# Attention query tiles taken in a configurable order, with the cross-engine event schedule and its consumers re-indexed

A Trainium2 kernel in raw Bass, reviewed for correctness before it was run.

## The reference

~~~python
import numpy as np
import jax
import jax.numpy as jnp
def _softmax(x, axis=-1):
    return jax.nn.softmax(x, axis=axis)
def _gelu(x):
    return jax.nn.gelu(x, approximate=True)
def _silu(x):
    return jax.nn.silu(x)
def _sigmoid(x):
    return jax.nn.sigmoid(x)
def _layernorm(x, axis=-1, eps=1e-05):
    m = jnp.mean(x, axis=axis, keepdims=True)
    v = jnp.var(x, axis=axis, keepdims=True)
    return (x - m) / jnp.sqrt(v + eps)
def _scatter_add(tgt, idx, src, axis=0):
    return tgt.at[idx].add(src)
def _segment_sum(src, seg, n):
    return jax.ops.segment_sum(src, seg, n)
kernel_name = 'mk_macaron_d1_jaxref_r8_3c3bdf'
def setup_inputs(seed: int=0):
    np.random.seed(seed)
    _w = jnp.asarray
    def _L0_attn_setup():
        import jax, jax.numpy as jnp
        import numpy as np
        EMBED_DIM = 256
        NUM_HEADS = 32
        NUM_KV_HEADS = 8
        HEAD_DIM = EMBED_DIM // NUM_HEADS
        KV_REPEAT = NUM_HEADS // NUM_KV_HEADS
        ROPE_BASE = 10000.0
        def rotate_half(x):
            x_even = x[..., ::2]
            x_odd = x[..., 1::2]
            return jnp.stack((-x_odd, x_even), axis=-1).reshape(x.shape)
        def rope_cos_sin(seq_len, dtype, start_pos=0):
            inv_freq = 1.0 / ROPE_BASE ** (jnp.arange(0, HEAD_DIM, 2, dtype=jnp.float32) / HEAD_DIM)
            pos = jnp.arange(start_pos, start_pos + seq_len, dtype=jnp.float32)
            freqs = jnp.outer(pos, inv_freq)
            cos = jnp.repeat(jnp.cos(freqs), 2, axis=-1).astype(dtype)
            sin = jnp.repeat(jnp.sin(freqs), 2, axis=-1).astype(dtype)
            return (cos[None, None], sin[None, None])
        key = jax.random.key(seed)
        ks = jax.random.split(key, 5)
        s = 0.02
        x = jax.random.normal(ks[0], (2, 256, EMBED_DIM), dtype=jnp.float32)
        Wq = jax.random.normal(ks[1], (EMBED_DIM, EMBED_DIM), dtype=jnp.float32) * s
        Wk = jax.random.normal(ks[2], (EMBED_DIM, NUM_KV_HEADS * HEAD_DIM), dtype=jnp.float32) * s
        Wv = jax.random.normal(ks[3], (EMBED_DIM, NUM_KV_HEADS * HEAD_DIM), dtype=jnp.float32) * s
        Wo = jax.random.normal(ks[4], (EMBED_DIM, EMBED_DIM), dtype=jnp.float32) * s
        return {'x': x, 'Wq': Wq, 'bq': jnp.zeros((EMBED_DIM,), jnp.float32), 'Wk': Wk, 'bk': jnp.zeros((NUM_KV_HEADS * HEAD_DIM,), jnp.float32), 'Wv': Wv, 'bv': jnp.zeros((NUM_KV_HEADS * HEAD_DIM,), jnp.float32), 'Wo': Wo, 'bo': jnp.zeros((EMBED_DIM,), jnp.float32)}
    _L0_attn_in = _L0_attn_setup()
    def _L0_ffn_setup():
        import jax, jax.numpy as jnp
        import numpy as np
        TOP_K = 4
        def _silu_and_mul(gu):
            g, u = jnp.split(gu, 2, axis=-1)
            return jax.nn.silu(g) * u
        key = jax.random.key(seed)
        ks = jax.random.split(key, 7)
        H, E, I, Is = (256, 16, 176, 704)
        s = 0.02
        return {'hidden_states': jax.random.normal(ks[0], (4, 128, H), dtype=jnp.float32), 'gate_w': jax.random.normal(ks[1], (E, H), dtype=jnp.float32) * s, 'sgate_w': jax.random.normal(ks[2], (1, H), dtype=jnp.float32) * s, 'w13': jax.random.normal(ks[3], (E, 2 * I, H), dtype=jnp.float32) * s, 'w2': jax.random.normal(ks[4], (E, H, I), dtype=jnp.float32) * s, 'shared_gate_up_w': jax.random.normal(ks[5], (2 * Is, H), dtype=jnp.float32) * s, 'shared_down_w': jax.random.normal(ks[6], (H, Is), dtype=jnp.float32) * s}
    _L0_ffn_in = _L0_ffn_setup()
    _d = {'L0_attn_x': _L0_attn_in['x'], 'L0_attn_Wq': _L0_attn_in['Wq'], 'L0_attn_bq': _L0_attn_in['bq'], 'L0_attn_Wk': _L0_attn_in['Wk'], 'L0_attn_bk': _L0_attn_in['bk'], 'L0_attn_Wv': _L0_attn_in['Wv'], 'L0_attn_bv': _L0_attn_in['bv'], 'L0_attn_Wo': _L0_attn_in['Wo'], 'L0_attn_bo': _L0_attn_in['bo'], 'L0_ffn_gate_w': _L0_ffn_in['gate_w'], 'L0_ffn_sgate_w': _L0_ffn_in['sgate_w'], 'L0_ffn_w13': _L0_ffn_in['w13'], 'L0_ffn_w2': _L0_ffn_in['w2'], 'L0_ffn_shared_gate_up_w': _L0_ffn_in['shared_gate_up_w'], 'L0_ffn_shared_down_w': _L0_ffn_in['shared_down_w']}
    _x0 = _d['L0_attn_x']
    _d['L0_attn_x'] = jax.random.normal(jax.random.fold_in(jax.random.key(seed), 1), (1, 1024, 256), dtype=_x0.dtype)
    del _x0
    return _d
def reference(L0_attn_x, L0_attn_Wq, L0_attn_bq, L0_attn_Wk, L0_attn_bk, L0_attn_Wv, L0_attn_bv, L0_attn_Wo, L0_attn_bo, L0_ffn_gate_w, L0_ffn_sgate_w, L0_ffn_w13, L0_ffn_w2, L0_ffn_shared_gate_up_w, L0_ffn_shared_down_w):
    def _L0_attn_ref(x, Wq, bq, Wk, bk, Wv, bv, Wo, bo):
        import jax, jax.numpy as jnp
        import numpy as np
        EMBED_DIM = 256
        NUM_HEADS = 32
        NUM_KV_HEADS = 8
        HEAD_DIM = EMBED_DIM // NUM_HEADS
        KV_REPEAT = NUM_HEADS // NUM_KV_HEADS
        ROPE_BASE = 10000.0
        def rotate_half(x):
            x_even = x[..., ::2]
            x_odd = x[..., 1::2]
            return jnp.stack((-x_odd, x_even), axis=-1).reshape(x.shape)
        def rope_cos_sin(seq_len, dtype, start_pos=0):
            inv_freq = 1.0 / ROPE_BASE ** (jnp.arange(0, HEAD_DIM, 2, dtype=jnp.float32) / HEAD_DIM)
            pos = jnp.arange(start_pos, start_pos + seq_len, dtype=jnp.float32)
            freqs = jnp.outer(pos, inv_freq)
            cos = jnp.repeat(jnp.cos(freqs), 2, axis=-1).astype(dtype)
            sin = jnp.repeat(jnp.sin(freqs), 2, axis=-1).astype(dtype)
            return (cos[None, None], sin[None, None])
        B, T, C = x.shape
        q = (x @ Wq + bq).reshape(B, T, NUM_HEADS, HEAD_DIM).transpose(0, 2, 1, 3)
        k = (x @ Wk + bk).reshape(B, T, NUM_KV_HEADS, HEAD_DIM).transpose(0, 2, 1, 3)
        v = (x @ Wv + bv).reshape(B, T, NUM_KV_HEADS, HEAD_DIM).transpose(0, 2, 1, 3)
        cos, sin = rope_cos_sin(T, q.dtype, start_pos=0)
        q = q * cos + rotate_half(q) * sin
        k = k * cos + rotate_half(k) * sin
        k_rep = jnp.repeat(k, KV_REPEAT, axis=1)
        v_rep = jnp.repeat(v, KV_REPEAT, axis=1)
        scale = np.sqrt(HEAD_DIM).astype(np.float32)
        scores = jnp.einsum('bhqd,bhkd->bhqk', q, k_rep) / scale
        qpos = jnp.arange(T)[:, None]
        kpos = jnp.arange(T)[None, :]
        scores = jnp.where((kpos > qpos)[None, None], -jnp.inf, scores)
        attn = jax.nn.softmax(scores, axis=-1)
        out = jnp.einsum('bhqk,bhkd->bhqd', attn, v_rep)
        out = out.transpose(0, 2, 1, 3).reshape(B, T, C)
        return out @ Wo + bo
    def _L0_ffn_ref(hidden_states, gate_w, sgate_w, w13, w2, shared_gate_up_w, shared_down_w):
        import jax, jax.numpy as jnp
        import numpy as np
        TOP_K = 4
        def _silu_and_mul(gu):
            g, u = jnp.split(gu, 2, axis=-1)
            return jax.nn.silu(g) * u
        B, S, H = hidden_states.shape
        x = hidden_states.reshape(-1, H)
        E = gate_w.shape[0]
        shared = _silu_and_mul(x @ shared_gate_up_w.T) @ shared_down_w.T
        shared = shared * jax.nn.sigmoid(x @ sgate_w.T)
        router_logits = x @ gate_w.T
        routing_weights = jax.nn.softmax(router_logits.astype(jnp.float32), axis=-1)
        topk_w, topk_ids = jax.lax.top_k(routing_weights, TOP_K)
        def body(acc, ew):
            w13_e, w2_e, e = ew
            coef = jnp.sum(jnp.where(topk_ids == e, topk_w, 0.0), axis=-1)
            h = _silu_and_mul(x @ w13_e.T)
            acc = acc + (h @ w2_e.T).astype(jnp.float32) * coef[:, None]
            return (acc, None)
        init = jnp.zeros((x.shape[0], H), dtype=jnp.float32)
        sparse_out, _ = jax.lax.scan(body, init, (w13, w2, jnp.arange(E)))
        out = shared + sparse_out.astype(x.dtype)
        return out.reshape(B, S, H)
    x = L0_attn_x
    x = x + 0.5 * _L0_ffn_ref(_layernorm(x, axis=-1), L0_ffn_gate_w, L0_ffn_sgate_w, L0_ffn_w13, L0_ffn_w2, L0_ffn_shared_gate_up_w, L0_ffn_shared_down_w)
    x = x + _L0_attn_ref(_layernorm(x, axis=-1), L0_attn_Wq, L0_attn_bq, L0_attn_Wk, L0_attn_bk, L0_attn_Wv, L0_attn_bv, L0_attn_Wo, L0_attn_bo)
    x = x + 0.5 * _L0_ffn_ref(_layernorm(x, axis=-1), L0_ffn_gate_w, L0_ffn_sgate_w, L0_ffn_w13, L0_ffn_w2, L0_ffn_shared_gate_up_w, L0_ffn_shared_down_w)
    return x
_drawn_inputs = setup_inputs
def setup_inputs(seed=0):
    import zlib
    import numpy as np
    out = dict(_drawn_inputs(seed))
    spreads = {'L0_attn_bq': (0.0, 0.8),
     'L0_attn_bk': (0.0, 0.8),
     'L0_attn_bv': (0.0, 0.281),
     'L0_attn_bo': (0.0, 0.1)}
    factors = {'L0_attn_Wq': 8.0,
     'L0_attn_Wk': 8.0,
     'L0_attn_Wv': 5.797,
     'L0_ffn_gate_w': 8.0,
     'L0_ffn_sgate_w': 8.0,
     'L0_ffn_w13': 8.0,
     'L0_ffn_w2': 8.0,
     'L0_ffn_shared_gate_up_w': 4.028,
     'L0_ffn_shared_down_w': 4.031}
    for name, (base, spread) in spreads.items():
        noise = np.random.default_rng([zlib.crc32(name.encode()), seed]).standard_normal(out[name].shape)
        drawn = base * np.exp(spread * noise) if base else spread * noise
        out[name] = jnp.asarray(drawn.astype(out[name].dtype))
    for name, factor in factors.items():
        out[name] = (out[name] * factor).astype(out[name].dtype)
    return out
~~~

## The kernel before

This version passed the check below.

Parts that the change does not touch are left out, as marked.

~~~python
import concourse.bass as bass
from concourse import mybir
from contextlib import ExitStack
F32, F16, BF16 = mybir.dt.float32, mybir.dt.float16, mybir.dt.bfloat16
ALU, ACT, AX = mybir.AluOpType, mybir.ActivationFunctionType, mybir.AxisListType
P = 128
T, D = 1024, 256
TT = T // P
KC = D // P
NE, FE, FS = 16, 176, 704
TOPK = 4
FEXP = NE * FE
MX = FEXP // P
MT = -(-(FEXP + FS) // P)
WC = 3 * D
NG = NE + 1
NC = 2
CH = T // NC
TPC = TT // NC
NH, NKV, HD = 32, 8, 8
GQ = NH // NKV
QW, KW = NH * HD, NKV * HD
QKV = QW + 2 * KW
ROW = 32
GLO = P // ROW
GHI = NKV // GLO
EPS = 1e-5
WS = 64.0
NEG = -1.0e30
SCALE = HD ** -0.5
RING = 3
RINGED = ("pj", "kx", "q1", "m", "q2", "f1", "f2b", "f3")
def coefficient_spans():
    spans = []
    for m in range(MT):
        f0 = m * P
        if m < MX:
            e = f0 // FE
            cut = min(P, (e + 1) * FE - f0)
            nxt = e + 1
        else:
            e, cut, nxt = NE, P, NE
        if cut == P:
            cut, nxt = P // 2, e
        spans.append([(m, 0, cut, e), (m, cut, P - cut, nxt)])
    return spans
def attention_schedule():
    PE, DVE, ACTE, POOL = range(4)
    streams = [[], [], [], []]
    for t in range(TT):
        streams[1] += [("pj", t), ("sp", t), ("kx", t)]
    k = 0
    for t in range(TT):
        streams[0].append(("q1", t))
        for h in range(NH):
            for kc in range(t // 4 + 1):
                streams[0].append(("m", k, t, h, kc))
                k += 1
        streams[0] += [("mx", t), ("q2", t)]
    n, last = 0, None
    for t in range(TT):
        for g in range(GHI):
            for kt in range(t + 1):
                streams[3] += [("st", n, pair, 2 * t + g, g, kt, t) for pair in range(2)]
                if last:
                    streams[3].append(("pv",) + last)
                    if last[3] == last[4]:
                        streams[3].append(("o", last[1]))
                last = (n, 2 * t + g, g, kt, t)
                n += 1
        streams[2] += [("f1", 2 * t), ("f1", 2 * t + 1), ("f2a", t), ("f2b", t), ("f3", t)]
    streams[3] += [("pv",) + last, ("o", last[1])]
    def work(e):
        kind, t = e[0], e[1]
        if kind == "pj":
            return [(PE, 1.0), (DVE, 0.8), (POOL, 3.0)], [("sp", t - 2)]
        if kind == "sp":
            return [(ACTE, 0.9), (DVE, 0.7)], [("pj", t)]
        if kind == "kx":
            return [(PE, 0.15), (ACTE, 1.1)], [("sp", t)]
        if kind == "q1":
            return [(PE, 0.5), (ACTE, 1.0)], [("kx", t)]
        if kind == "m":
            cols = min(4, e[2] + 1 - 4 * e[4]) * P
            return [(PE, 0.06 + cols / 2400), (DVE, 0.07 + cols / 960)], [("q1", e[2])]
        if kind == "mx":
            return [(DVE, 0.6)], []
        if kind == "q2":
            return [(PE, 0.5), (ACTE, 1.0)], [("mx", t), ("last_st", t - 2)]
        if kind == "st":
            diag = e[5] == e[6]
            return [(PE, 0.9 if diag else 0.45), (ACTE, 0.95)], [("q2", e[6]), ("st", e[1] - 1, e[2])]
        if kind == "pv":
            return [(PE, 1.4)], [("st", t, 1), ("o", e[2] - 1)]
        if kind == "o":
            return [(ACTE, 0.55)], [("last_pv", t), ("f1", t - 2)]
        if kind == "f1":
            return [(PE, 0.5), (DVE, 0.9)], [("o", t), ("f2a", t // 2 - 1)]
        if kind == "f2a":
            return [(ACTE, 0.3), (DVE, 0.4)], [("f1", 2 * t + 1)]
        if kind == "f2b":
            return [(PE, 0.25), (ACTE, 0.55)], [("f2a", t)]
        return [(PE, 0.7), (DVE, 0.4)], [("f2b", t)]
    free, done, ring, events, at = [0.0] * 4, {}, [0.0] * RING, [], [0] * 4
    def start(e):
        ops, after = work(e)
        begin = free[ops[0][0]]
        for a in after:
            if min(x for x in a[1:2]) < 0:
                continue
            if a not in done:
                return None
            begin = max(begin, done[a])
        if e[0] in RINGED:
            begin = max(begin, ring[0])
        return begin
    while any(at[i] < len(streams[i]) for i in range(4)):
        ready = [(b, i) for i in range(4) if at[i] < len(streams[i])
                 for b in [start(streams[i][at[i]])] if b is not None]
        begin, i = min(ready)
        e = streams[i][at[i]]
        at[i] += 1
        now = begin
        for engine, cost in work(e)[0]:
            now = max(now, free[engine]) + cost
            free[engine] = now
            now += 0.15
        done[e if e[0] != "st" else e[:3]] = now
        if e[0] == "pv":
            done[("last_pv", e[2])] = now
        if e[0] == "st":
            done[("last_st", e[6])] = now
        if e[0] in RINGED:
            ring = ring[1:] + [now]
        events.append(e)
    return events
def build(nc, x_in, w_in, gate_in, qkvo_in, bias_in, rope_in, ident_in, mask_in, out, stages=3):
    ctx = ExitStack()
    with ctx:
        def sb(name, shape, dt):
            return ctx.enter_context(nc.sbuf_tensor(name, shape, dt))
        def sem(name):
            return ctx.enter_context(nc.semaphore(name))
        psum = ctx.enter_context(nc.psum_tensor("psum", [P, 8 * 512], F32))
        bank = [psum[:, 512 * i:512 * (i + 1)] for i in range(8)]
        coef_dram = [nc.dram_tensor(f"coef_dram{f}", (NG, T), F32).ap() for f in range(2)]
        x_res = sb("x_res", [P, TT, D], F32)
        xT = sb("xT", [P, 2, KC, T], F16)
        W_hi = sb("W_hi", [P, MT, WC], F16)
        W_lo = sb("W_lo", [P, MT, WC], F16)
# ... lines 151 to 169 left out
        C = R2[:, 2048:4096].rearrange("p (s n) -> p s n", s=2)
        qaug = R2[:, :].bitcast(F16).rearrange("p (t h r) -> p t h r", t=TT, r=ROW)
        prob = R1[:, :].rearrange("p (s g n) -> p s g n", s=2, g=GLO)
        kT = sb("kT", [P, NKV, T], F16)
        qkvo_f = kT[:, :, :].rearrange("p g n -> p (g n)").bitcast(F32)[:, 0:KC * (QKV + D)]\
# ... lines 175 to 179 left out
        rot_b = sb("rot_b", [P, QW + KW], F32)
        qT1 = sb("qT1", [P, 2, GHI * GQ, P], F16)
        qT2 = sb("qT2", [P, 2, GHI * GQ, P], F16)
        m_part = sb("m_part", [P, NH, 2], F32)
        m_row = sb("m_row", [P, NH], F32)
        oT = sb("oT", [P, 2, 512], F32)
        o_rs = sb("o_rs", [P, 2, GQ, GLO], F32)
        o_tok = sb("o_tok", [P, D], F32)
        o_hl = sb("o_hl", [P, 2, D], F16)
        oTT = sb("oTT", [P, 2, KC, P], F16)
        st = sb("st", [P, TT, 6], F32)
        mv = sb("mv", [P, TT, 2], F32)
        sd = sb("sd", [P, TT], F32)
        rs = sb("rs", [P, TT], F32)
        lg = sb("lg", [P, TT, NG], F32)
        mx = sb("mx", [P, TT], F32)
        ex = sb("ex", [P, TT, NG], F32)
        den = sb("den", [P, TT, 2], F32)
# ... lines 198 to 247 left out
        s_free = [sem(f"s_free{i}") for i in range(RING)]
        s_m = sem("s_m")
        s_st = sem("s_st")
        s_exp = sem("s_exp")
# ... lines 252 to 255 left out
        N_CONST = 5 * 16
        events = attention_schedule()
        turn = {e: n for n, e in enumerate(e for e in events if e[0] in RINGED)}
        last_m = {e[2]: e for e in events if e[0] == "m"}
        ring_bank = [bank[4], bank[5], bank[7]]
        unit_end = {e[2]: e[1] + 1 for e in events if e[0] == "pv"}
        def filled(eng, e):
            eng.wait_ge(s_fill[turn[e] % RING], turn[e] // RING + 1)
            return ring_bank[turn[e] % RING]
        def taken(eng, e):
            eng.wait_ge(s_free[turn[e] % RING], turn[e] // RING + 1)
        def free_of(e):
            return s_free[turn[e] % RING]
        block = ctx.enter_context(nc.Block())
        @block.sync
        def _(sp):
            xv = x_in.rearrange("(t p) d -> t p d", p=P)
            for t in range(TT):
                sp.dma_start(x_res[:, t, :], xv[t]).then_inc(s_x[t], 16)
            sp.dma_start(gate_f[:], gate_in).then_inc(s_const, 16)
            sp.dma_start(ident[:], ident_in).then_inc(s_const, 16)
            sp.dma_start(maskf[:], mask_in).then_inc(s_const, 16)
            sp.dma_start(bias[:], bias_in).then_inc(s_const, 16)
            sp.dma_start(rope[:], rope_in).then_inc(s_const, 16)
            sp.dma_start(qkvo_f, qkvo_in).then_inc(s_qkvo, 16)
            def coefficients(f):
                sp.wait_ge(s_cT, 2 * (f + 1))
                sp.dma_start(coef_dram[f], cT[:]).then_inc(s_cdram, 16)
                sp.wait_ge(s_cdram, 16 * (f + 1))
                for m, pair in enumerate(coefficient_spans()):
                    M = f * MT + m
                    if M >= 2:
                        sp.wait_ge(s_hc[0], M - 1)
                        sp.wait_ge(s_hc[1], M - 1)
                    for _, p0, n, e in pair:
                        sp.dma_start(C[p0:p0 + n, m % 2, :],
                                     coef_dram[f][e:e + 1, :].to_broadcast([n, T])).then_inc(s_C[m % 2], 16)
            coefficients(0)
            if stages == 3:
                coefficients(1)
            ov = out.rearrange("(t p) d -> p t d", p=P)
            for b in range(4):
                sp.wait_ge(s_res, {1: b + 1, 2: 4, 3: 4 + b + 1}[stages])
                if stages == 2:
                    taken(sp, ('f3', 2 * b))
                    taken(sp, ('f3', 2 * b + 1))
                sp.dma_start(ov[:, 2 * b:2 * b + 2, :], x_res[:, 2 * b:2 * b + 2, :]).then_inc(s_out, 16)
            sp.wait_ge(s_out, 64)
        @block.gpsimd
        def _(pool):
            def weighted(f, m, j, c):
                M = f * MT + m
                pool.wait_ge(s_v[c], M + 1)
                pool.wait_ge(s_C[j], 32 * (M // 2 + 1) if isinstance(M, int) else 16 * (M - j) + 32)
                if not isinstance(M, int) or M >= 1:
                    pool.wait_ge(s_hlo[c], M)
                nc.gpsimd.tensor_tensor(hc[:, c, :], v[:, j, c, :], C[:, j, c * CH:(c + 1) * CH],
                                        ALU.mult).then_inc(s_hc[c], 1)
            def constants():
                pool.wait_ge(s_qkvo_l, 1)
                nc.gpsimd.memset(kT[:, :, :].rearrange("p g n -> p (g n)").bitcast(F32), 0.0)
                nc.gpsimd.memset(kaug[:], 0.0)
                nc.gpsimd.memset(vals[:], 0.0).then_inc(s_pool, 1)
                pool.wait_ge(s_pool, 1)
                nc.gpsimd.memset(kaug[:, :, :, 24:26], 1.0)
                nc.gpsimd.memset(vals[:, :, :, HD:HD + 1], 1.0).then_inc(s_ready, 1)
            def ffn(f, between=None):
                def step(s, j):
                    for c in range(NC):
                        weighted(f, s - 1, 1 - j, c)
                step(1, 1)
                step(2, 0)
                if between:
                    between()
                step(3, 1)
                with pool.Fori(2, MT // 2 - 1) as i:
# ... lines 332 to 338 left out
            if stages == 1:
                return
            for c in range(NC):
                pool.wait_ge(s_y[c], MT)
            nc.gpsimd.memset(qaug[:, :, :, 24:32], 0.0).then_inc(s_ready, 1)
            for t in range(TT):
                taken(pool, ("pj", t))
                if t >= 2:
                    pool.wait_ge(s_qklo, t - 1)
# ... lines 348 to 368 left out
        def _(act):
# ... lines 370 to 390 left out
            def silu(f, m, c):
                M = f * MT + m
# ... lines 393 to 396 left out
            def high(f, m, j, c):
                M = f * MT + m
# ... lines 399 to 440 left out
            if stages == 1:
                return
            layer_norm(1)
            for e in events:
                kind, t = e[0], e[1]
                if kind == "sp":
                    act.wait_ge(s_rot, t + 1)
                    if t == 0:
# ... lines 449 to 453 left out
                    nc.scalar.activation(kaug[:, t].rearrange("p h (a d) -> p h a d", d=HD)[:, :, 0:2, :],
                                         k.to_broadcast([P, NKV, 2, HD]), ACT.Copy).then_inc(s_qkhi, 1)
                elif kind == "kx":
                    ps = filled(act, e)[:, 0:P].bitcast(F16).rearrange("p (a n) -> p a n", a=GHI)
                    for g in range(GLO):
                        rows = slice(ROW * g, ROW * (g + 1))
                        ins = nc.scalar.activation(kT[rows, g:NKV:GLO, t * P:(t + 1) * P], ps[rows], ACT.Copy)
                    ins.then_inc(free_of(e), 1)
                elif kind in ("q1", "q2"):
                    ps = filled(act, e)
                    dst = qT1 if kind == "q1" else qT2
                    nc.scalar.activation(dst[:, t % 2].rearrange("p a n -> p (a n)"), ps.bitcast(F16),
                                         ACT.Copy).then_inc(free_of(e), 1)
                elif kind == "st":
                    n, pair = e[1], e[2]
                    act.wait_ge(s_st, 2 * n + pair + 1)
                    if n >= 2:
                        act.wait_ge(s_pv, n - 1)
                    nc.scalar.activation(prob[:, n % 2, 2 * pair:2 * pair + 2, :].rearrange("p g n -> p (g n)"),
                                         psum[:, 1024 * pair:1024 * (pair + 1)], ACT.Exp,
                                         scale=SCALE).then_inc(s_exp, 1)
                elif kind == "o":
                    u = t
                    act.wait_ge(s_pv, unit_end[u])
                    if u >= 2:
                        taken(act, ("f1", u - 2))
                    nc.scalar.activation(oT[:, u % 2, :], bank[6], ACT.Copy).then_inc(s_oT, 1)
                elif kind == "f2a":
                    taken(act, ("f1", 2 * t))
                    taken(act, ("f1", 2 * t + 1))
                    nc.scalar.activation(o_hl[:, 0], o_tok[:], ACT.Copy).then_inc(s_ohi, 1)
                elif kind == "f2b":
                    ps = filled(act, e)
                    nc.scalar.activation(oTT[:, :, :, :].rearrange("p a k n -> p (a k n)"),
                                         ps[:, 0:256].bitcast(F16), ACT.Copy).then_inc(free_of(e), 1)
            if stages == 3:
                layer_norm(2)
                ffn(1)
        @block.vector
        def _(dve):
            chain = [0]
            def link(ins):
                chain[0] += 1
                ins.then_inc(s_dve, 1)
                dve.wait_ge(s_dve, chain[0])
            def layer_norm(r):
                for t in range(TT):
                    if r == 0:
                        dve.wait_ge(s_x[t], 16)
                    elif r == 1:
                        dve.wait_ge(s_res, t // 2 + 1)
                    else:
                        taken(dve, ("f3", t))
                    ins = nc.vector.bn_stats(st[:, t, :], x_res[:, t, :])
                link(ins)
                for t in range(TT):
                    ins = nc.vector.bn_aggr(mv[:, t, :], st[:, t, :])
                link(ins)
                nc.vector.tensor_scalar(mv[:, :, 1], mv[:, :, 1], EPS, None, ALU.add).then_inc(s_var, 1)
                dve.wait_ge(s_sd, r + 1)
                link(nc.vector.reciprocal(rs[:], sd[:]))
                def low(t):
                    dve.wait_ge(s_xh, r * TT + t + 1)
                    nc.vector.tensor_tensor(x_hl[:, 1, t, :], xn[:, t, :], x_hl[:, 0, t, :],
                                            ALU.subtract).then_inc(s_xl, 1)
                for t in range(TT):
                    nc.vector.tensor_scalar(xn[:, t, :], x_res[:, t, :], mv[:, t, 0:1], rs[:, t:t + 1],
                                            ALU.subtract, ALU.mult).then_inc(s_xn, 1)
                    if t >= 1:
                        low(t - 1)
                low(TT - 1)
            def router(f):
                dve.wait_ge(s_lg, f + 1)
                link(nc.vector.tensor_scalar(lg[:], bank[6][:, 0:TT * NG].rearrange("p (t e) -> p t e", t=TT),
                                             1.0 / WS, None, ALU.mult))
                link(nc.vector.tensor_reduce(mx[:], lg[:, :, 0:NE], axis=AX.X, op=ALU.max))
                nc.vector.tensor_tensor(lg[:, :, 0:NE], lg[:, :, 0:NE],
                                        mx[:, :].unsqueeze(2).to_broadcast([P, TT, NE]), ALU.subtract)
                nc.vector.tensor_scalar(lg[:, :, NE:NG], lg[:, :, NE:NG], -1.0, None, ALU.mult).then_inc(s_d, 1)
                dve.wait_ge(s_ex, f + 1)
                nc.vector.tensor_reduce(den[:, :, 0:1], ex[:, :, 0:NE], axis=AX.X, op=ALU.add)
                link(nc.vector.tensor_scalar(den[:, :, 1:2], ex[:, :, NE:NG], 1.0, None, ALU.add))
                link(nc.vector.reciprocal(rden[:], den[:]))
# ... lines 537 to 554 left out
            def gated(f, m, j, c):
                M = f * MT + m
# ... lines 557 to 561 left out
            def low(f, m, j, c):
                M = f * MT + m
# ... lines 564 to 605 left out
            nc.vector.scalar_tensor_tensor(out=gate_h[:, 1], in0=gate_f[:], scalar=WS, in1=gate_h[:, 0],
                                           op0=ALU.mult, op1=ALU.subtract).then_inc(s_glo, 1)
            weights_low(0, 0)
            ffn(0)
            if stages == 1:
                return
            layer_norm(1)
            for e in events:
                kind, t = e[0], e[1]
                if kind == "pj":
                    ps = filled(dve, e)
                    if t >= 2:
                        dve.wait_ge(s_rot, t - 1)
                    nc.vector.scalar_tensor_tensor(out=qkv[:, t % 2, :], in0=ps[:, 0:QKV], scalar=1.0 / WS,
                                                   in1=bias[:, 0:QKV], op0=ALU.mult,
                                                   op1=ALU.add).then_inc(free_of(e), 1)
                    taken(dve, e)
                    if t == 0:
                        dve.wait_ge(s_ready, 1)
                    nc.vector.tensor_copy(vals[:, t, :, 0:HD],
                                          qkv[:, t % 2, QW + KW:QKV].rearrange("p (h d) -> p h d", d=HD)
                                          ).then_inc(s_vals, 1)
                elif kind == "sp":
                    dve.wait_ge(s_qkhi, t + 1)
                    q = rot_a[:, t % 2, 0:QW].rearrange("p (h d) -> p h d", d=HD)
                    k = rot_a[:, t % 2, QW:QW + KW].rearrange("p (h d) -> p h d", d=HD)
                    nc.vector.tensor_tensor(qaug[:, t, :, HD:2 * HD], q, qaug[:, t, :, 0:HD], ALU.subtract)
                    nc.vector.tensor_tensor(kaug[:, t, :, 2 * HD:3 * HD], k, kaug[:, t, :, 0:HD],
                                            ALU.subtract).then_inc(s_qklo, 1)
                elif kind == "m":
                    _, k, t, h, kc = e
                    ps = filled(dve, e)
                    n = min(4, t + 1 - 4 * kc) * P
                    nc.vector.tensor_reduce(m_part[:, h, kc:kc + 1], ps[:, 0:n], axis=AX.X,
                                            op=ALU.max).then_inc(free_of(e), 1)
                elif kind == "mx":
                    taken(dve, last_m[t])
                    if t >= 4:
                        link(nc.vector.tensor_tensor(m_row[:], m_part[:, :, 0], m_part[:, :, 1], ALU.max))
                    else:
                        link(nc.vector.tensor_copy(m_row[:], m_part[:, :, 0]))
                    link(nc.vector.tensor_scalar(qaug[:, t, :, 24], m_row[:], -1.0, None, ALU.mult))
                    nc.vector.scalar_tensor_tensor(out=qaug[:, t, :, 25], in0=m_row[:], scalar=-1.0,
                                                   in1=qaug[:, t, :, 24], op0=ALU.mult,
                                                   op1=ALU.subtract).then_inc(s_m, 1)
                    dve.wait_ge(s_m, t + 1)
                elif kind == "f1":
                    u = t
                    ps = filled(dve, e).rearrange("p (j g r) -> p j g r", j=GQ, g=GLO)
                    if u >= 2:
                        taken(dve, ("f1", u - 2))
                    link(nc.vector.reciprocal(o_rs[:, u % 2], ps[:, :, :, HD]))
                    if u % 2 == 0 and u >= 2:
                        dve.wait_ge(s_olo, u // 2)
                    o = o_tok[:, (u % 2) * P:(u % 2 + 1) * P].rearrange("p (g j d) -> p j g d", g=GLO, j=GQ)
                    nc.vector.tensor_tensor(o, ps[:, :, :, 0:HD],
                                            o_rs[:, u % 2].unsqueeze(3).to_broadcast([P, GQ, GLO, HD]),
                                            ALU.mult).then_inc(free_of(e), 1)
                elif kind == "f2a":
                    dve.wait_ge(s_ohi, t + 1)
                    nc.vector.tensor_tensor(o_hl[:, 1], o_tok[:], o_hl[:, 0], ALU.subtract).then_inc(s_olo, 1)
                elif kind == "f3":
                    ps = filled(dve, e)
                    dve.wait_ge(s_xb, t + 1)
                    nc.vector.scalar_tensor_tensor(out=x_res[:, t, :], in0=ps[:, 0:D], scalar=1.0 / WS,
                                                   in1=x_res[:, t, :], op0=ALU.mult,
                                                   op1=ALU.add).then_inc(free_of(e), 1)
            if stages == 3:
                layer_norm(2)
                ffn(1)
        @block.tensor
        def _(pe):
            def split_product(o, stat, mov, k_parts, first=True, last=True, **kw):
                n = 0
                for k in range(k_parts):
                    for a, b in ((0, 0), (0, 1), (1, 0)):
                        ins = nc.tensor.matmul(o, stat(a, k), mov(b, k), start=first and n == 0,
                                               stop=last and n == 3 * k_parts - 1, **kw)
                        n += 1
                return ins
            def layer_norm(r):
                for t in range(TT):
                    pe.wait_ge(s_xl, r * TT + t + 1)
                    if t >= 4:
                        pe.wait_ge(s_xT, r * TT + t - 3)
                    ps = bank[t % 4][:, 0:256].bitcast(F16)
                    for a in range(2):
                        for k in range(KC):
                            q = a * KC + k
                            ins = nc.tensor.transpose(ps[:, q * P:(q + 1) * P],
                                                      x_hl[:, a, t, k * P:(k + 1) * P], ident16[:])
                    ins.then_inc(s_xps, 1)
            def gate_up(f, m, c):
                M = f * MT + m
                if f == 0:
                    pe.wait_ge(s_wlo, m + 1)
                if not isinstance(M, int) or M >= 1:
                    pe.wait_ge(s_v[c], M)
                parts = (W_hi, W_lo)
                for u in range(2):
# ... lines 706 to 710 left out
            def down(f, m, j, c, first=False, last=False):
                M = f * MT + m
                pe.wait_ge(s_hlo[c], M + 1)
                parts = (W_hi, W_lo)
                for t in range(c * TPC, (c + 1) * TPC):
                    o = bank[4 + t // 2][:, (t % 2) * D:(t % 2 + 1) * D]
                    ins = split_product(o, lambda a, k: hT[:, a, j, t * P:(t + 1) * P],
                                        lambda b, k: parts[b][:, m, 2 * D:3 * D], 1,
                                        first=first and t % 2 == 0, last=last, skip_group_check=True)
                ins.then_inc(s_y[c], 1)
            def ffn(f):
                for t in range(TT):
                    pe.wait_ge(s_xT, f * 2 * TT + t + 1)
                    if f == 0 and t == 0:
                        pe.wait_ge(s_glo, 1)
                    ins = split_product(bank[6][:, t * NG:(t + 1) * NG],
                                        lambda a, k: xT[:, a, k, t * P:(t + 1) * P],
# ... lines 728 to 735 left out
                step(1, 1)
                pe.wait_ge(s_cf, f + 1)
                for t in range(TT):
                    ins = nc.tensor.transpose(bank[7 - t // 4][0:NG, (t % 4) * P:(t % 4 + 1) * P],
                                              cf[:, t, :], ident[:])
                    if t % 4 == 3:
                        ins.then_inc(s_cps, 1)
                for c in range(NC):
                    gate_up(f, 2, c)
                    if c == 0:
                        pe.wait_ge(s_cT, 2 * (f + 1))
                    down(f, 0, 0, c, first=True)
                step(3, 1)
                with pe.Fori(2, MT // 2 - 1) as i:
                    step(2 * i, 0)
                    step(2 * i + 1, 1)
                step(MT - 2, 0)
                step(MT - 1, 1)
                for c in range(NC):
                    down(f, MT - 2, 0, c)
                for c in range(NC):
                    down(f, MT - 1, 1, c, last=True)
            pe.wait_ge(s_ident, 1)
            layer_norm(0)
            ffn(0)
            if stages == 1:
                return
            layer_norm(1)
            for e in events:
                kind, t = e[0], e[1]
                if kind in RINGED:
                    k = turn[e]
                    out_bank, full = ring_bank[k % RING], s_fill[k % RING]
                    if k >= RING:
                        pe.wait_ge(s_free[k % RING], k // RING)
                if kind == "pj":
                    pe.wait_ge(s_xT, TT + t + 1)
                    split_product(out_bank[:, 0:QKV], lambda a, k: xT[:, a, k, t * P:(t + 1) * P],
                                  lambda b, k: qkvo_h[:, b, k, 0:QKV], KC).then_inc(full, 1)
                elif kind == "kx":
                    pe.wait_ge(s_qklo, t + 1)
                    ps = out_bank[:, 0:P].bitcast(F16)
                    for a in range(GHI):
                        ins = nc.tensor.transpose(ps[:, a * P:(a + 1) * P],
                                                  kaug[:, t, GLO * a:GLO * (a + 1), :].rearrange("p h r -> p (h r)"),
                                                  ident16[:])
                    ins.then_inc(full, 1)
                elif kind in ("q1", "q2"):
                    if kind == "q2":
                        pe.wait_ge(s_m, t + 1)
                    else:
                        taken(pe, ("kx", t))
                    ps = out_bank.bitcast(F16)
                    for q in range(GHI * GQ):
                        ins = nc.tensor.transpose(ps[:, q * P:(q + 1) * P],
                                                  qaug[:, t, GLO * q:GLO * (q + 1), :].rearrange("p h r -> p (h r)"),
                                                  ident16[:])
                    ins.then_inc(full, 1)
                elif kind == "m":
                    _, k, t, h, kc = e
                    if (h, kc) == (0, 0):
                        taken(pe, ("q1", t))
                    g = h // (GQ * GLO) * GLO + h % GLO
                    n = min(4, t + 1 - 4 * kc) * P
                    diag = kc == t // 4
                    if diag:
                        nc.tensor.matmul(out_bank[:, n - P:n], identb[:], maskb[:, 0, :],
                                         start=True, stop=False, skip_group_check=True)
                    nc.tensor.matmul(out_bank[:, 0:n], qT1[:, t % 2, h // GLO, :],
                                     kT[:, g, kc * 512:kc * 512 + n], start=not diag, stop=True,
                                     skip_group_check=diag).then_inc(full, 1)
                elif kind == "st":
                    _, n, pair, u, gh, kt, t = e
                    if n >= 1:
                        pe.wait_ge(s_exp, 2 * (n - 1) + pair + 1)
                    if kt == 0 and pair == 0:
                        taken(pe, ("q2", t))
                    for gl in (2 * pair, 2 * pair + 1):
                        ins = nc.tensor.matmul(bank[gl], kT[:, gh * GLO + gl, kt * P:(kt + 1) * P],
                                               qT2[:, t % 2, gh * GQ:(gh + 1) * GQ, :], start=True, stop=kt != t)
                        if kt == t:
                            ins = nc.tensor.matmul(bank[gl].rearrange("p (j n) -> p j n", j=GQ), identb[:],
                                                   maskb[:, 1, :].unsqueeze(1).to_broadcast([P, GQ, P]),
                                                   start=False, stop=True)
                    ins.then_inc(s_st, 1)
                elif kind == "pv":
                    _, n, u, gh, kt, t = e
                    pe.wait_ge(s_exp, 2 * n + 2)
                    if kt == 0:
                        pe.wait_ge(s_vals, t + 1)
                    if kt == 0 and u >= 1:
                        pe.wait_ge(s_oT, u)
                    for gl in range(GLO):
                        ins = nc.tensor.matmul(bank[6][32 * gl:32 * (gl + 1), :], vals[:, kt, gh * GLO + gl, :],
                                               prob[:, n % 2, gl, :], start=kt == 0, stop=kt == t)
                    ins.then_inc(s_pv, 1)
                elif kind == "f1":
                    u = t
                    pe.wait_ge(s_oT, u + 1)
                    for j in range(GQ):
                        ins = nc.tensor.transpose(out_bank[:, j * P:(j + 1) * P], oT[:, u % 2, j * P:(j + 1) * P],
                                                  ident[:])
                    ins.then_inc(full, 1)
                elif kind == "f2b":
                    pe.wait_ge(s_olo, t + 1)
                    ps = out_bank[:, 0:256].bitcast(F16)
                    for a in range(2):
                        for k in range(KC):
                            q = a * KC + k
                            ins = nc.tensor.transpose(ps[:, q * P:(q + 1) * P], o_hl[:, a, k * P:(k + 1) * P],
                                                      ident16[:])
                    ins.then_inc(full, 1)
                elif kind == "f3":
                    taken(pe, ("f2b", t))
                    split_product(out_bank[:, 0:D], lambda a, k: oTT[:, a, k, :],
                                  lambda b, k: qkvo_h[:, b, k, QKV:QKV + D], KC).then_inc(full, 1)
            if stages == 3:
                layer_norm(2)
                ffn(1)
def kernel(L0_attn_x, L0_attn_Wq, L0_attn_bq, L0_attn_Wk, L0_attn_bk, L0_attn_Wv, L0_attn_bv, L0_attn_Wo,
# ... lines 856 to 864 left out
    r = run_bass_kernel_spmd(nc, [arrays], core_ids=[0])
    return r.results[0]["out_dram"].reshape(shape)
def program_and_arrays(np, bacc, x, Wq, bq, Wk, bk, Wv, bv, Wo, bo, gate_w, sgate_w, w13, w2, sgu, sdn, stages=3):
    f32 = np.float32
    x, Wq, bq, Wk, bk, Wv, bv, Wo, bo, gate_w, sgate_w, w13, w2, sgu, sdn = (
        np.asarray(a) for a in (x, Wq, bq, Wk, bk, Wv, bv, Wo, bo, gate_w, sgate_w, w13, w2, sgu, sdn))
    def lhs(rows):
        full = np.zeros((MT * P, D), f32)
        full[:len(rows)] = rows
        return full.reshape(MT, P, KC, P).transpose(0, 3, 2, 1).reshape(MT, P, D)
    gate_rows = np.concatenate([w13[:, :FE].reshape(FEXP, D), sgu[:FS]])
    up_rows = np.concatenate([w13[:, FE:].reshape(FEXP, D), sgu[FS:]])
# ... lines 877 to 879 left out
    gates = np.concatenate([gate_w, sgate_w]).T.reshape(KC, P, NG).transpose(1, 0, 2)
    order = np.arange(QW).reshape(GHI, GLO, GQ, HD).transpose(0, 2, 1, 3).reshape(-1)
    qkvo = np.concatenate([Wq[:, order], Wk, Wv, Wo], axis=1).reshape(KC, P, QKV + D).transpose(1, 0, 2)
    biases = np.broadcast_to(np.concatenate([bq[order], bk, bv, bo]), (P, QKV + D))
    inv = (f32(1.0) / np.power(f32(10000.0), np.arange(0, HD, 2, dtype=f32) / f32(HD))).astype(f32)
    ang = np.repeat(np.outer(np.arange(T, dtype=f32), inv).astype(f32), 2, axis=1)
    sign = np.tile(np.array([-1.0, 1.0], f32), HD // 2)
# ... lines 887 to 894 left out
    aps = [nc.dram_tensor(k, a.shape, F32, kind="ExternalInput").ap() for k, a in arrays.items()]
    out = nc.dram_tensor("out_dram", (T, D), F32, kind="ExternalOutput").ap()
    build(nc, *aps, out, stages=stages)
    return nc, arrays, x.shape
~~~

## The change

The attention phase used to take its eight query tiles in ascending order. It now takes them in `ORDER = (3, 7, 6, 5, 4, 2, 1, 0)`, so work can start once four key tiles are ready and the phase ends on the short tiles, which leaves a small tail. Events carry the position `i`, and each engine maps it to the tile with `ORDER[i]` where it touches `qaug`, `kT`, `vals`, the mask or `x_res`. The double buffers `qT1` and `qT2` and the count of `s_m` stay keyed by position, and `LEAD` adds a tunable bias per stream to the greedy scheduler.

~~~diff
--- before.py
+++ after.py
@@ -28,8 +28,10 @@
 WS = 64.0
 NEG = -1.0e30
 SCALE = HD ** -0.5
 RING = 3
+LEAD = (0.0, 0.0, 0.0, 0.0)
+ORDER = (3, 7, 6, 5, 4, 2, 1, 0)
 RINGED = ("pj", "kx", "q1", "m", "q2", "f1", "f2b", "f3")
 def coefficient_spans():
     spans = []
     for m in range(MT):
@@ -49,27 +51,27 @@
     streams = [[], [], [], []]
     for t in range(TT):
         streams[1] += [("pj", t), ("sp", t), ("kx", t)]
     k = 0
-    for t in range(TT):
-        streams[0].append(("q1", t))
+    for i, t in enumerate(ORDER):
+        streams[0].append(("q1", i))
         for h in range(NH):
             for kc in range(t // 4 + 1):
-                streams[0].append(("m", k, t, h, kc))
+                streams[0].append(("m", k, i, h, kc))
                 k += 1
-        streams[0] += [("mx", t), ("q2", t)]
+        streams[0] += [("mx", i), ("q2", i)]
     n, last = 0, None
-    for t in range(TT):
+    for i, t in enumerate(ORDER):
         for g in range(GHI):
             for kt in range(t + 1):
-                streams[3] += [("st", n, pair, 2 * t + g, g, kt, t) for pair in range(2)]
+                streams[3] += [("st", n, pair, 2 * i + g, g, kt, i) for pair in range(2)]
                 if last:
                     streams[3].append(("pv",) + last)
-                    if last[3] == last[4]:
+                    if last[3] == ORDER[last[4]]:
                         streams[3].append(("o", last[1]))
-                last = (n, 2 * t + g, g, kt, t)
+                last = (n, 2 * i + g, g, kt, i)
                 n += 1
-        streams[2] += [("f1", 2 * t), ("f1", 2 * t + 1), ("f2a", t), ("f2b", t), ("f3", t)]
+        streams[2] += [("f1", 2 * i), ("f1", 2 * i + 1), ("f2a", i), ("f2b", i), ("f3", i)]
     streams[3] += [("pv",) + last, ("o", last[1])]
     def work(e):
         kind, t = e[0], e[1]
         if kind == "pj":
@@ -78,21 +80,21 @@
             return [(ACTE, 0.9), (DVE, 0.7)], [("pj", t)]
         if kind == "kx":
             return [(PE, 0.15), (ACTE, 1.1)], [("sp", t)]
         if kind == "q1":
-            return [(PE, 0.5), (ACTE, 1.0)], [("kx", t)]
+            return [(PE, 0.5), (ACTE, 1.0)], [("kx", ORDER[t])]
         if kind == "m":
-            cols = min(4, e[2] + 1 - 4 * e[4]) * P
+            cols = min(4, ORDER[e[2]] + 1 - 4 * e[4]) * P
             return [(PE, 0.06 + cols / 2400), (DVE, 0.07 + cols / 960)], [("q1", e[2])]
         if kind == "mx":
             return [(DVE, 0.6)], []
         if kind == "q2":
             return [(PE, 0.5), (ACTE, 1.0)], [("mx", t), ("last_st", t - 2)]
         if kind == "st":
-            diag = e[5] == e[6]
+            diag = e[5] == ORDER[e[6]]
             return [(PE, 0.9 if diag else 0.45), (ACTE, 0.95)], [("q2", e[6]), ("st", e[1] - 1, e[2])]
         if kind == "pv":
-            return [(PE, 1.4)], [("st", t, 1), ("o", e[2] - 1)]
+            return [(PE, 1.4)], [("st", t, 1), ("o", e[2] - 1)] + [("pj", e[4])]
         if kind == "o":
             return [(ACTE, 0.55)], [("last_pv", t), ("f1", t - 2)]
         if kind == "f1":
             return [(PE, 0.5), (DVE, 0.9)], [("o", t), ("f2a", t // 2 - 1)]
@@ -116,9 +118,9 @@
         return begin
     while any(at[i] < len(streams[i]) for i in range(4)):
         ready = [(b, i) for i in range(4) if at[i] < len(streams[i])
                  for b in [start(streams[i][at[i]])] if b is not None]
-        begin, i = min(ready)
+        _, i, begin = min((b - LEAD[i], i, b) for b, i in ready)
         e = streams[i][at[i]]
         at[i] += 1
         now = begin
         for engine, cost in work(e)[0]:
@@ -296,10 +298,10 @@
             ov = out.rearrange("(t p) d -> p t d", p=P)
             for b in range(4):
                 sp.wait_ge(s_res, {1: b + 1, 2: 4, 3: 4 + b + 1}[stages])
                 if stages == 2:
-                    taken(sp, ('f3', 2 * b))
-                    taken(sp, ('f3', 2 * b + 1))
+                    taken(sp, ('f3', ORDER.index(2 * b)))
+                    taken(sp, ('f3', ORDER.index(2 * b + 1)))
                 sp.dma_start(ov[:, 2 * b:2 * b + 2, :], x_res[:, 2 * b:2 * b + 2, :]).then_inc(s_out, 16)
             sp.wait_ge(s_out, 64)
         @block.gpsimd
         def _(pool):
@@ -502,9 +504,9 @@
                         dve.wait_ge(s_x[t], 16)
                     elif r == 1:
                         dve.wait_ge(s_res, t // 2 + 1)
                     else:
-                        taken(dve, ("f3", t))
+                        taken(dve, ("f3", ORDER.index(t)))
                     ins = nc.vector.bn_stats(st[:, t, :], x_res[:, t, :])
                 link(ins)
                 for t in range(TT):
                     ins = nc.vector.bn_aggr(mv[:, t, :], st[:, t, :])
@@ -632,24 +634,26 @@
                     nc.vector.tensor_tensor(qaug[:, t, :, HD:2 * HD], q, qaug[:, t, :, 0:HD], ALU.subtract)
                     nc.vector.tensor_tensor(kaug[:, t, :, 2 * HD:3 * HD], k, kaug[:, t, :, 0:HD],
                                             ALU.subtract).then_inc(s_qklo, 1)
                 elif kind == "m":
-                    _, k, t, h, kc = e
+                    _, k, i, h, kc = e
+                    t = ORDER[i]
                     ps = filled(dve, e)
                     n = min(4, t + 1 - 4 * kc) * P
                     nc.vector.tensor_reduce(m_part[:, h, kc:kc + 1], ps[:, 0:n], axis=AX.X,
                                             op=ALU.max).then_inc(free_of(e), 1)
                 elif kind == "mx":
-                    taken(dve, last_m[t])
+                    i, t = t, ORDER[t]
+                    taken(dve, last_m[i])
                     if t >= 4:
                         link(nc.vector.tensor_tensor(m_row[:], m_part[:, :, 0], m_part[:, :, 1], ALU.max))
                     else:
                         link(nc.vector.tensor_copy(m_row[:], m_part[:, :, 0]))
                     link(nc.vector.tensor_scalar(qaug[:, t, :, 24], m_row[:], -1.0, None, ALU.mult))
                     nc.vector.scalar_tensor_tensor(out=qaug[:, t, :, 25], in0=m_row[:], scalar=-1.0,
                                                    in1=qaug[:, t, :, 24], op0=ALU.mult,
                                                    op1=ALU.subtract).then_inc(s_m, 1)
-                    dve.wait_ge(s_m, t + 1)
+                    dve.wait_ge(s_m, i + 1)
                 elif kind == "f1":
                     u = t
                     ps = filled(dve, e).rearrange("p (j g r) -> p j g r", j=GQ, g=GLO)
                     if u >= 2:
@@ -665,8 +669,9 @@
                     dve.wait_ge(s_ohi, t + 1)
                     nc.vector.tensor_tensor(o_hl[:, 1], o_tok[:], o_hl[:, 0], ALU.subtract).then_inc(s_olo, 1)
                 elif kind == "f3":
                     ps = filled(dve, e)
+                    t = ORDER[t]
                     dve.wait_ge(s_xb, t + 1)
                     nc.vector.scalar_tensor_tensor(out=x_res[:, t, :], in0=ps[:, 0:D], scalar=1.0 / WS,
                                                    in1=x_res[:, t, :], op0=ALU.mult,
                                                    op1=ALU.add).then_inc(free_of(e), 1)
@@ -780,10 +785,11 @@
                                                   kaug[:, t, GLO * a:GLO * (a + 1), :].rearrange("p h r -> p (h r)"),
                                                   ident16[:])
                     ins.then_inc(full, 1)
                 elif kind in ("q1", "q2"):
+                    i, t = t, ORDER[t]
                     if kind == "q2":
-                        pe.wait_ge(s_m, t + 1)
+                        pe.wait_ge(s_m, i + 1)
                     else:
                         taken(pe, ("kx", t))
                     ps = out_bank.bitcast(F16)
                     for q in range(GHI * GQ):
@@ -791,36 +797,39 @@
                                                   qaug[:, t, GLO * q:GLO * (q + 1), :].rearrange("p h r -> p (h r)"),
                                                   ident16[:])
                     ins.then_inc(full, 1)
                 elif kind == "m":
-                    _, k, t, h, kc = e
+                    _, k, i, h, kc = e
+                    t = ORDER[i]
                     if (h, kc) == (0, 0):
-                        taken(pe, ("q1", t))
+                        taken(pe, ("q1", i))
                     g = h // (GQ * GLO) * GLO + h % GLO
                     n = min(4, t + 1 - 4 * kc) * P
                     diag = kc == t // 4
                     if diag:
                         nc.tensor.matmul(out_bank[:, n - P:n], identb[:], maskb[:, 0, :],
                                          start=True, stop=False, skip_group_check=True)
-                    nc.tensor.matmul(out_bank[:, 0:n], qT1[:, t % 2, h // GLO, :],
+                    nc.tensor.matmul(out_bank[:, 0:n], qT1[:, i % 2, h // GLO, :],
                                      kT[:, g, kc * 512:kc * 512 + n], start=not diag, stop=True,
                                      skip_group_check=diag).then_inc(full, 1)
                 elif kind == "st":
-                    _, n, pair, u, gh, kt, t = e
+                    _, n, pair, u, gh, kt, i = e
+                    t = ORDER[i]
                     if n >= 1:
                         pe.wait_ge(s_exp, 2 * (n - 1) + pair + 1)
                     if kt == 0 and pair == 0:
-                        taken(pe, ("q2", t))
+                        taken(pe, ("q2", i))
                     for gl in (2 * pair, 2 * pair + 1):
                         ins = nc.tensor.matmul(bank[gl], kT[:, gh * GLO + gl, kt * P:(kt + 1) * P],
-                                               qT2[:, t % 2, gh * GQ:(gh + 1) * GQ, :], start=True, stop=kt != t)
+                                               qT2[:, i % 2, gh * GQ:(gh + 1) * GQ, :], start=True, stop=kt != t)
                         if kt == t:
                             ins = nc.tensor.matmul(bank[gl].rearrange("p (j n) -> p j n", j=GQ), identb[:],
                                                    maskb[:, 1, :].unsqueeze(1).to_broadcast([P, GQ, P]),
                                                    start=False, stop=True)
                     ins.then_inc(s_st, 1)
                 elif kind == "pv":
-                    _, n, u, gh, kt, t = e
+                    _, n, u, gh, kt, i = e
+                    t = ORDER[i]
                     pe.wait_ge(s_exp, 2 * n + 2)
                     if kt == 0:
                         pe.wait_ge(s_vals, t + 1)
                     if kt == 0 and u >= 1:
~~~

## The check

The check is the build for the chip, then a run in the instruction-level simulator with its race detector on. The run must end, and the outputs must be finite and agree with the reference within bounds. The ways it can end:

A. it passes
B. a data race: two accesses to the same memory (SBUF, PSUM or DRAM) that nothing orders, a PSUM bank conflict among them
C. a semaphore race: a wait that different increments can meet, or an increment or clear that is not ordered with a wait and can change what the wait sees
D. deadlock or hang: instructions wait on each other for ever, whether the build finds the cycle, the simulator stops, or the run times out
E. NaN or inf turns up in an output or on the way
F. wrong values: finite, but they differ from the reference by more than the check allows
G. a read of memory that was never written or still holds another tile's data, or an access out of bounds
H. the build refuses the kernel: no space, an operand or instruction that the hardware rules do not allow, or a check of the builder such as low-precision accumulation
I. the chip stops the program with an error

## The review, before the run

**Indices.** `streams`, `work`, `last_m` and `unit_end` use positions consistently. In `pv`, `e[4]` is `kt`, so the new `("pj", e[4])` dependency is correct. ACT still writes `dst[:, t % 2]` with t as the position, which matches the PE's `qT1[:, i % 2]` and `qT2[:, i % 2]`. `s_m` counts positions on both DVE and PE. Safe.

**Keys and values.** `q1` takes `("kx", ORDER[i])`, and kx runs in ascending order, so kT is written up to tile t. `s_vals >= t+1` covers every kt. Safe.

**x_res.** f3 maps to `ORDER[t]` and waits on `s_xb`. Layer norm 2 and the stage-2 output use `ORDER.index`. Safe.

**qT1, oT, o_tok, o_hl, oTT, prob, bank 6, ring banks.** Their guards are unchanged and follow position, unit or ring turn. PE, ACT and DVE walk one event list, GpSimd takes the tiles of `pj` and `sp` in the same ascending order in its own loop, and every wait names earlier work, so there is no deadlock. Safe.

**qT2 (least trusted).** ACT writes `qT2[:, i % 2]` at q2(i). The PE reads it in every st of position i. No semaphore protects the st reads of position i-2 from this write: ACT waits only for `filled`. Protection therefore depends on all st(i-2) preceding q2(i) in the event list.

The scheduler should ensure that through `("last_st", t - 2)`. However, `done[("last_st", e[6])] = now` is set by every st, so the key exists after the first one. From then on q2 is held back only by time, and `min((b - LEAD[i], i, b) ...)` gives ties to stream 0.

In ascending order this held, because each tile's m phase outlasts the previous tile's st work. The new order descends, so a long st backlog meets short m phases.

Counting n units (two st pairs plus one pv):
- Positions 0 to 7 need 8, 16, 14, 12, 10, 6, 4 and 2 units.
- m events win ties, and about six fit per unit (seven to eight for the narrow tiles). f1, f2b and f3 also lose ring ties to m, so they run mostly in the gaps around q2.
- Positions 2, 3 and 4 have 64 m events each, which let roughly 11 to 13 units through. Positions 5, 6 and 7 have only 32, which let about 5 to 7 through.

Stepping the cost model from q2(1), with st(1) starting at n=8:
- q2(2) falls at about n=20, q2(3) at 31 and q2(4) at 42. All are safe.
- q2(5) needs n=49 and comes just after it.
- q2(6) needs n=59 but becomes ready at about n=55. Stream 3 then sits behind an `o` event waiting for ACT, so q2(6) is emitted with about four units of position 4 left. Those st events will use tile 1's queries and maxima.
- q2(7) needs n=65 but becomes eligible once n=60 is emitted. A tie with the next st comes around n=61 to 63, and stream 0 wins it.

**Race or only wrong values.** After q2(6), q1(7) and m(7) reach the PE before the next st. Their ring waits and `taken` order the PE behind the ACT copy, so that overwrite is ordered but numerically wrong.

After q2(7) stream 0 is empty, and the PE goes straight to an st of position 5. Its only live wait is `s_exp >= 2*(n-1)+pair+1`, an exp that ACT issued before the q2 copy. At kt 0, `taken(pe, ("q2", i))` names position 5, which was met long before. So the ACT write and PE read of `qT2[:, 1]` have nothing between them. That is a data race, and it would be reported before the outputs are compared.

**Numerics.** Wrong queries give exponents not bounded by their maxima. prob appears to be F32, so results should stay finite. The symptom would be wrong rows in the tiles at positions 4 and 5.

**Residual doubt.** The unit counts are hand-stepped. The shortfall at q2(6) is about four units, and at q2(7) several units, so small errors should not rescue it.

Chances: A 0.10, B 0.62, C 0.01, D 0.02, E 0.02, F 0.21, G 0.01, H 0.005, I 0.005.

Forecast: B.

## The result

The version failed with a data race.

~~~text
RaceCondition: Single-core race (core 0)
WRITE(qT2) without proper synchronization with prior op READ(qT2) which is PE instruction #2911, but this WRITE is only synchronized with PE instructions through #2908.
Prior Instruction I-5908 :  PE Matmult out=[dt.float32@psum_set+512:[[4096, 128], [1, 512]]] in=[dt.float16@qT2_set+1024:[[2048, 128], [1, 512]], dt.float16@kT_set+1280:[[8192, 128], [1, 128]]] start_tensor_calc=True stop_tensor_calc=False tile_size=(128, 128) tile_position=(0, 0) 
Current Instruction I-1320 : ACT Activation wait:S[s_fill1]>=145 out=[dt.float16@qT2_set+1024:[[2048, 128], [1, 1024]]] in=[dt.float16@psum_set+5120:[[8192, 128], [1, 1024]], 0, 1, 0] func=ActivationFunctionType.Copy  update:S[s_free1]++1
~~~

## The repair

A later version passed the same check. Against the failing version:

~~~diff
--- before.py
+++ after.py
@@ -122,21 +122,21 @@
         _, i, begin = min((b - LEAD[i], i, b) for b, i in ready)
         e = streams[i][at[i]]
         at[i] += 1
         now = begin
         for engine, cost in work(e)[0]:
             now = max(now, free[engine]) + cost
             free[engine] = now
             now += 0.15
         done[e if e[0] != "st" else e[:3]] = now
-        if e[0] == "pv":
+        if e[0] == "pv" and e[4] == ORDER[e[5]]:
             done[("last_pv", e[2])] = now
-        if e[0] == "st":
+        if e[0] == "st" and e[2:3] + e[4:6] == (1, GHI - 1, ORDER[e[6]]):
             done[("last_st", e[6])] = now
         if e[0] in RINGED:
             ring = ring[1:] + [now]
         events.append(e)
     return events
 def build(nc, x_in, w_in, gate_in, qkvo_in, bias_in, rope_in, ident_in, mask_in, out, stages=3):
     ctx = ExitStack()
     with ctx:
         def sb(name, shape, dt):
~~~

## Why

**The lines.** ACT copies the q2 result into `dst[:, t % 2]`, and the PE reads it in every `st` of that position as `qT2[:, i % 2, ...]`. No semaphore makes ACT wait for the `st` reads of position i-2. The only protection is emission order. If the last `st` of i-2 precedes q2(i) in the event list, it also precedes q2's transposes on the PE, and ACT's wait on `s_fill` covers it.

The scheduler was meant to ensure that order with `("last_st", t - 2)`. But `if e[0] == "st": done[("last_st", e[6])] = now` records the key at every `st`, so the first one satisfies the dependency. This line is old. The ascending order passed the check, and the change made the weakness active by putting the short tiles last.

**Which events raced.** The write waits for `s_fill1` >= 145, which is ring turn 3·144 + 1 = 433.
- The pj, kx, q1, m and q2 events number 8 + 8 + 8 + 384 + 8 = 416. Through q2(6), even with all 32 f1, f2b and f3 events before it, the turn is at most 413. So the write is q2(7), with 18 f events before it: four full positions plus f1(8) and f1(9).
- The read uses offset 1024 (slot 1, gh 0), bank 1 (gl 1) and `kT` offset 1280 = 1024 + 2·128 (kt 2). `stop_tensor_calc=False` under `stop=kt != t` means kt equals t, so the tile is 2, at position 5.
- Position 5 starts at n = 8+16+14+12+10 = 60, so this is `st` n = 62, pair 0.

**The message.** ACT is synchronized through #2908, which fits the last transpose of q2(7). Numbers #2909 to #2911 then fit the gl 0 score, the gl 0 mask and the gl 1 score of `st` 62, emitted straight after q2(7). That `st` waits only for `s_exp` >= 123, the exp of n = 61 pair 0, which ACT issues before the copy. Pair 1 waits for 124, with the same gap. Neither side waits for the other.

From n = 63 the accesses are ordered, but the wrong way. `st` 63 waits for 125, an exp that ACT issues after the copy. So n = 63 to 65, the second head group of tile 2, would use tile 0's queries.

**The repair.** The new `st` condition, `e[2:3] + e[4:6] == (1, GHI - 1, ORDER[e[6]])`, records the key only for pair 1 of the last head group's diagonal tile. That is the last `st` of the position. q2(i) can then be emitted only after every read of i-2, so the existing `s_fill` wait orders the copy after them. This cures the fault: it removes both the race and the wrong queries.

The `pv` condition does not bear on the fault. In stream 3 each `o` already follows its unit's last `pv`, so the key held the final time anyway. `LEAD` is all zeros and leaves the choice equal to `min(ready)`.

**Not settled.** No run shows whether q2(6) was also emitted early, or what the outputs would have been.

## On a chip

Yes: the code gives the PE's reads for n = 62 and ACT's write no wait that orders them, and the Trainium skill's "Trainium Architecture — The Big Picture" calls unsynchronized access to one memory by independent engines a real hazard. Whichever way that race falls, the code orders the reads for n = 63 to 65 after the overwrite, so part of tile 2's attention would use tile 0's queries. This was not run on a chip.

## The review in hindsight

The review was right in letter, buffer and events. The deciding step was reading `done[("last_st", e[6])] = now` as set by every `st`, after finding that nothing but emission order protects `qT2`. It then separated an ordered overwrite from a race by asking which wait the PE meets next after q2(7). Its answer, an exp "that ACT issued before the q2 copy", fits the read that the message names at n = 62, inside its predicted range of 61 to 63.

One flaw is real. It states that q2(6) "is emitted with about four units of position 4 left" as a fact and adds the consequence for those `st` events. That came from hand-stepping the cost model, as its residual doubt admits, and no run above confirms it. The forecast did not need it.

It also left out that reads from n = 63 on wait for an exp issued after the copy. Those values would be wrong even without a race.

## What to carry to other kernels

When a buffer's reuse is protected only by the order of a generated schedule, check that the scheduler's dependency names the last reader. A key that every event of a kind overwrites is satisfied by the first one and holds the next step back only by estimated time. Changing the order or length of the work can turn such a key from harmless into a race, even though the line itself is untouched. After an early overwrite, follow the reader's waits up to each later read: check whether one of them depends on the overwrite, which separates reads that race from reads that are ordered the wrong way.
